# A change to a kernel

A Trainium2 kernel in Tile for eight cores. Each change is traced through the code before it is run; then its result is given, and at the end why.

## The inputs

From the reference program:

~~~python
kernel_name = 'mk_prb_d1_jaxref_r8_6be1d0'
_drawn_inputs = setup_float32
def setup_float32(seed: int=0):
    np.random.seed(seed)
    _w = jnp.asarray
    def _L0_attn_setup():
        import jax, jax.numpy as jnp
        import numpy as np
        import math
        HIDDEN = 128
        HEADS = 16
        HEAD_DIM = HIDDEN // HEADS
        B, S = (2, 256)
        def _xavier(key, shape):
            fan_in, fan_out = (shape[1], shape[0])
            limit = math.sqrt(6.0 / (fan_in + fan_out))
            return jax.random.uniform(key, shape, jnp.float32, -limit, limit)
        key = jax.random.key(0)
        ks = jax.random.split(key, 5)
        x = jax.random.normal(ks[0], (B, S, HIDDEN), jnp.float32)
        Wq = _xavier(ks[1], (HIDDEN, HIDDEN))
        Wk = _xavier(ks[2], (HIDDEN, HIDDEN))
        Wv = _xavier(ks[3], (HIDDEN, HIDDEN))
        Wo = _xavier(ks[4], (HIDDEN, HIDDEN))
        bq = jnp.zeros((HIDDEN,), jnp.float32)
        bk = jnp.zeros((HIDDEN,), jnp.float32)
        bv = jnp.zeros((HIDDEN,), jnp.float32)
        bo = jnp.zeros((HIDDEN,), jnp.float32)
        return {'x': x, 'Wq': Wq, 'bq': bq, 'Wk': Wk, 'bk': bk, 'Wv': Wv, 'bv': bv, 'Wo': Wo, 'bo': bo}
    _L0_attn_in = _L0_attn_setup()
    def _L0_ffn_setup():
        import jax, jax.numpy as jnp
        import numpy as np
        key = jax.random.key(0)
        k1, k2, k3 = jax.random.split(key, 3)
        B, T, D, E = (4, 256, 128, 8)
        x = jax.random.normal(k1, (B, T, D), dtype=jnp.float32)
        gate_w = jax.random.normal(k2, (E, D), dtype=jnp.float32) * (1.0 / np.sqrt(D))
        bound = float(np.sqrt(6.0 / (D + D)))
        We = jax.random.uniform(k3, (E, D, D), dtype=jnp.float32, minval=-bound, maxval=bound)
        return {'x': x, 'gate_w': gate_w, 'We': We}
    _L0_ffn_in = _L0_ffn_setup()
    _d = {'L0_attn_x': _L0_attn_in['x'], 'L0_attn_Wq': _L0_attn_in['Wq'], 'L0_attn_bq': _L0_attn_in['bq'], 'L0_attn_Wk': _L0_attn_in['Wk'], 'L0_attn_bk': _L0_attn_in['bk'], 'L0_attn_Wv': _L0_attn_in['Wv'], 'L0_attn_bv': _L0_attn_in['bv'], 'L0_attn_Wo': _L0_attn_in['Wo'], 'L0_attn_bo': _L0_attn_in['bo'], 'L0_ffn_gate_w': _L0_ffn_in['gate_w'], 'L0_ffn_We': _L0_ffn_in['We']}
    _x0 = _d['L0_attn_x']
    _d['L0_attn_x'] = jax.random.normal(jax.random.fold_in(jax.random.key(0), 1), (32, 256, 128), dtype=_x0.dtype)
    del _x0
    return _d
def setup_float32(seed=0):
    import zlib
    import numpy as np
    out = dict(_drawn_inputs(seed))
    spreads = {'L0_attn_bq': (0.0, 0.582),
     'L0_attn_bk': (0.0, 0.8),
     'L0_attn_bv': (0.0, 0.1),
     'L0_attn_bo': (0.0, 0.1)}
    factors = {}
    for name, (base, spread) in spreads.items():
        noise = np.random.default_rng([zlib.crc32(name.encode()), seed]).standard_normal(out[name].shape)
        drawn = base * np.exp(spread * noise) if base else spread * noise
        out[name] = jnp.asarray(drawn.astype(out[name].dtype))
    for name, factor in factors.items():
        out[name] = (out[name] * factor).astype(out[name].dtype)
    return out
def setup_inputs():
    return {k: jnp.asarray(v).astype(jnp.bfloat16) for k, v in setup_float32(0).items()}
~~~

## The kernel

This version passes the check below.

~~~python
import numpy as np
import ml_dtypes
from concourse import mybir
import concourse.bass as bass
from concourse.libnrt import (
    PhysicalAddress,
    get_dma_mask_from_physical,
    logical_to_physical_core_id,
)
BF = mybir.dt.bfloat16
F32 = mybir.dt.float32
AF = mybir.ActivationFunctionType
OP = mybir.AluOpType
AX = mybir.AxisListType
NEG = -1e30
def input_shard_spec():
    return {"L0_attn_x": (("core_a", "core_b", "hbm"), None, None)}
def bc(ap, axis, n):
    ap = ap.unsqueeze(axis)
    shape = list(ap.shape)
    shape[axis] = n
    return ap.to_broadcast(shape)
def constants():
    p = np.arange(128)
    ident = np.eye(128)
    r = p % 32
    col = np.arange(128)
    maskl = (r[:, None] == (col % 32)[None, :]).astype(np.float64)
    nat = 2 * (r % 16) + r // 16
    maskr = np.where(nat[:, None] > nat[None, 0:32], NEG, 0.0)
    kmask = ((p[:, None] % 32) // 8 == np.arange(128)[None, :] // 32).astype(np.float64)
    vmask = (p[:, None] // 32 == np.arange(4)[None, :]).astype(np.float64)
    selbo = np.zeros((128, 128))
    selbo[9, :] = 1.0
    ones = np.ones((128, 128))
    parts = dict(ident=ident, maskl=maskl, maskr=maskr, kmask=kmask,
                 vmask=vmask, selbo=selbo, ones=ones)
    off, o = {}, 0
    for k, v in parts.items():
        off[k] = (o, o + v.shape[1])
        o += v.shape[1]
    blob = np.concatenate(list(parts.values()), axis=1).astype(ml_dtypes.bfloat16)
    return blob, off
CHUNKS = [[0, 4], [1, 3], [2, 5, 6, 7]]
PIECES = {0: [(0, 128)], 1: [(32, 32), (64, 64)], 2: [(64, 64)], 3: [(96, 32)]}
def kernel(tc, ins, outs):
    nc = tc.nc
    x = ins["L0_attn_x"]
    out = outs[0]
    blob, off = constants()
    blob_d = nc.inline_tensor(blob.view(np.uint8), name="cblob").bitcast(BF)
    NB = blob.shape[1]
    scale = float(1.0 / np.sqrt(8.0))
    nc.scalar.preload_act_table_set("natural_log_exp_and_others")
    wscr = nc.dram_tensor("wscr", [64, 128], BF)
    with tc.sbuf_pool(name="sb", bufs=1) as sb, tc.sbuf_pool(name="eb", bufs=4) as eb, \
            tc.psum_pool(name="ps", bufs=1) as ps:
        def T(shape, dt, name):
            return sb.tile(shape, dt, name=name)
        xt = T([128, 4, 2, 128], BF, "xt")
        cb = T([128, NB], BF, "cb")
        rows = T([10, 128], BF, "rows")
        w4 = T([128, 4, 128], BF, "w4")
        we = T([128, 8, 128], BF, "we")
        C = {k: cb[:, a:b] for k, (a, b) in off.items()}
        rowsA = T([2, 128], BF, "rowsA")
        def xload(b0, b1):
            nc.sync.dma_start(out=xt[:, b0:b1].rearrange("p b t d -> p b (t d)"),
                              in_=x[b0:b1].rearrange("b (p t) d -> p b (t d)", t=2))
        def wload(i, n):
            nc.sync.dma_start(out=w4[:, i], in_=ins["L0_attn_" + n][:, :])
        xload(0, 1)
        nc.sync.dma_start(out=cb[:], in_=blob_d[:, :])
        wload(0, "Wq")
        wload(1, "Wk")
        for i, n in enumerate(["bq", "bk"]):
            nc.sync.dma_start(out=rowsA[i:i + 1, :], in_=ins["L0_attn_" + n][:].unsqueeze(0))
        xload(1, 4)
        nc.gpsimd.dma_start(out=rows[0:8, :], in_=ins["L0_ffn_gate_w"][:, :])
        for i, n in enumerate(["bv", "bo"]):
            nc.gpsimd.dma_start(out=rows[8 + i:9 + i, :], in_=ins["L0_attn_" + n][:].unsqueeze(0))
        wload(2, "Wv")
        wload(3, "Wo")
        nc.sync.dma_start(out=we[:], in_=ins["L0_ffn_We"][:, :, :].rearrange("e d m -> d e m"))
        SA = ps.tile([128, 3, 512], F32, name="SA")
        SB = ps.tile([128, 2, 512], F32, name="SB")
        AV = ps.tile([128, 2, 4, 4, 9], F32, name="AV")
        MI = ps.tile([128, 512], F32, name="MI")
        FV = ps.tile([128, 512], F32, name="FV")
        MIb = MI[:].bitcast(BF).rearrange("p (a b) -> p a b", b=128)
        FVb = FV[:].bitcast(BF).rearrange("p (a b) -> p a b", b=128)
        SBb = SB[:].rearrange("p a b -> p (a b)").bitcast(BF).rearrange("p (a b) -> p a b", b=128)
        stats = T([128, 8, 6], F32, "stats")
        mv = T([128, 8, 2], F32, "mv")
        lnv = T([128, 8], F32, "lnv")
        rstd = T([128, 8], F32, "rstd")
        epsc = T([128, 1], F32, "epsc")
        nc.vector.memset(epsc[:], 1e-5)
        xn = T([128, 8, 128], BF, "xn")
        xT = T([128, 8, 128], BF, "xT")
        xnT = T([128, 4, 8, 2, 16], BF, "xnT")
        wT = T([128, 4, 128], BF, "wT")
        gT = T([128, 8], BF, "gT")
        bT = T([128, 4], F32, "bT")
        bqs = T([128, 1], F32, "bqs")
        bvb = T([128, 128], BF, "bvb")
        QT = T([128, 4, 256], BF, "QT")
        KT = T([128, 4, 8, 32], BF, "KT")
        Kz = T([128, 4, 8, 128], BF, "Kz")
        Vc = T([128, 4, 32, 9], BF, "Vc")
        Vx = T([128, 4, 32, 4, 9], BF, "Vx")
        vm = T([128, 4], F32, "vm")
        at = T([128, 4, 2, 128], BF, "at")
        attnT = T([128, 4, 256], BF, "attnT")
        rec = T([128, 4, 2, 16], F32, "rec")
        xc = T([128, 4, 256], F32, "xc")
        cbc = T([128, 128], F32, "cbc")
        wbt = T([128, 8, 8, 128], BF, "wbt")
        xs = T([128, 8, 8, 128], BF, "xs")
        yo = T([128, 4, 256], BF, "yo")
        recv = T([128, 8, 4, 256], BF, "recv")
        mm = nc.tensor.matmul
        def ln(b):
            for t in range(2):
                i = 2 * b + t
                nc.vector.bn_stats(stats[:, i], xt[:, b, t])
                nc.vector.bn_aggr(mv[:, i], stats[:, i])
            s = slice(2 * b, 2 * b + 2)
            nc.scalar.activation(lnv[:, s], mv[:, s, 1], AF.Ln, bias=epsc[:], scale=1.0)
            nc.scalar.activation(rstd[:, s], lnv[:, s], AF.Exp, scale=-0.5)
            for t in range(2):
                i = 2 * b + t
                nc.vector.tensor_scalar(xn[:, i], xt[:, b, t], mv[:, i, 0:1], rstd[:, i:i + 1],
                                        OP.subtract, OP.mult)
        def xTrans(b):
            for t in range(2):
                nc.tensor.transpose(FVb[:, t], xt[:, b, t], C["ident"])
            nc.scalar.activation(xT[:, 2 * b:2 * b + 2], FVb[:, 0:2], AF.Copy)
        def xnTrans(b):
            for t in range(2):
                nc.tensor.transpose(MIb[:, t], xn[:, 2 * b + t], C["ident"])
            nc.vector.tensor_copy(xnT[:, b].rearrange("d k t p -> d t k p"),
                                  MIb[:, 0:2].rearrange("d t (k p) -> d t k p", p=16))
        def wqk():
            for i in range(2):
                nc.tensor.transpose(SBb[:, i], w4[:, i], C["ident"])
            nc.scalar.activation(wT[:, 0:2], SBb[:, 0:2], AF.Copy)
            nc.tensor.transpose(SBb[:, 8, 0:2], rowsA[:], C["ident"][0:2, 0:2])
            nc.vector.tensor_copy(bT[:, 0:2], SBb[:, 8, 0:2])
            nc.vector.tensor_scalar(bqs[:], bT[:, 0:1], scale, None, OP.mult)
        def wvo():
            for i in range(2, 4):
                nc.tensor.transpose(SBb[:, i], w4[:, i], C["ident"])
            nc.scalar.activation(wT[:, 2:4], SBb[:, 2:4], AF.Copy)
            nc.gpsimd.memset(Vc[:, :, :, 8:9], 1.0)
            nc.vector.tensor_copy(vm[:], C["vmask"])
        def wgate():
            nc.tensor.transpose(FVb[:, 7, 0:10], rows[:], C["ident"][0:10, 0:10])
            nc.vector.tensor_copy(gT[:], FVb[:, 7, 0:8])
            nc.vector.tensor_copy(bT[:, 2:4], FVb[:, 7, 8:10])
        def qk(b):
            r = xnT[:, b].rearrange("d k t p -> d (k t p)")
            mm(MI[:, 0:256], lhsT=wT[:, 0], rhs=r, start=True, stop=True)
            mm(MI[:, 256:512], lhsT=wT[:, 1], rhs=r, start=True, stop=True)
            nc.vector.tensor_scalar(KT[:, b].rearrange("d k p -> d (k p)"), MI[:, 256:512],
                                    bT[:, 1:2], None, OP.add)
            nc.scalar.activation(QT[:, b], MI[:, 0:256], AF.Identity, bias=bqs[:], scale=scale)
            nc.vector.tensor_tensor(Kz[:, b].rearrange("p k (j c) -> p k j c", j=4), bc(KT[:, b], 2, 4),
                                    bc(C["kmask"].rearrange("p (j c) -> p j c", j=4), 1, 8), OP.mult)
        def vproj(b):
            wv = wT[:, 2].rearrange("d (s j e) -> d j s e", s=4, j=4)
            for kb in range(8):
                l = xnT[:, b, kb].rearrange("d t p -> d (t p)")
                for j in range(4):
                    mm(MI[32 * j:32 * j + 32, 32 * kb:32 * kb + 32], lhsT=l, rhs=wv[:, j],
                       start=(kb == 0), stop=(kb == 7), skip_group_check=True)
            nc.vector.tensor_copy(Vc[:, b, :, 0:8], MI[:, 0:256].rearrange("p (a e) -> p a e", e=8))
            for j in range(4):
                nc.gpsimd.tensor_scalar(Vx[:, b, :, j], Vc[:, b], vm[:, j:j + 1], 1.0, OP.mult, OP.mult)
        def gates():
            for i in range(8):
                mm(FV[:, 128 + 8 * i:136 + 8 * i], lhsT=xT[:, i], rhs=gT[:], start=(i == 0), stop=(i == 7),
                   skip_group_check=True)
            mm(FV[:, 192:200], lhsT=C["ones"], rhs=gT[:], start=False, stop=True, skip_group_check=True)
            z0 = T([128, 8, 8], F32, "z0")
            G = T([128, 8], F32, "G")
            nc.vector.tensor_copy(z0[:], FV[:, 128:192])
            nc.vector.tensor_copy(G[:], FV[:, 192:200])
            mg = T([128, 8, 8], F32, "mg")
            v1 = T([128, 8], F32, "v1")
            v2 = T([128, 8], F32, "v2")
            eq = T([128, 8, 8], F32, "eq")
            z2 = T([128, 8, 8], F32, "z2")
            sel = T([128, 8, 8], F32, "sel")
            ez = T([128, 8, 8], F32, "ez")
            sm = T([128, 8], F32, "sm")
            rs = T([128, 8], F32, "rs")
            wb = T([128, 8, 8], BF, "wb")
            V = nc.vector
            V.tensor_tensor(mg[:], bc(mv[:, :, 0], 2, 8), bc(G[:], 1, 8), OP.mult)
            V.tensor_tensor(z0[:], z0[:], mg[:], OP.subtract)
            V.tensor_reduce(v1[:], z0[:], AX.X, OP.max)
            V.tensor_tensor(z0[:], z0[:], bc(v1[:], 2, 8), OP.subtract)
            V.tensor_scalar(eq[:], z0[:], 0.0, -3e38, OP.is_ge, OP.mult)
            V.tensor_tensor(z2[:], z0[:], eq[:], OP.add)
            V.tensor_reduce(v2[:], z2[:], AX.X, OP.max)
            V.tensor_tensor(sel[:], z0[:], bc(v2[:], 2, 8), OP.is_ge)
            V.tensor_tensor(z0[:], z0[:], bc(rstd[:], 2, 8), OP.mult)
            nc.scalar.activation(ez[:], z0[:], AF.Exp)
            V.tensor_tensor(ez[:], ez[:], sel[:], OP.mult)
            V.tensor_reduce(sm[:], ez[:], AX.X, OP.add)
            V.reciprocal(rs[:], sm[:])
            V.tensor_tensor(wb[:], ez[:], bc(rs[:], 2, 8), OP.mult)
            nc.tensor.transpose(FVb[0:64, 6], wb[:].rearrange("p a e -> p (a e)"), C["ident"])
            wts = T([64, 128], BF, "wts")
            V.tensor_copy(wts[:], FVb[0:64, 6])
            nc.sync.dma_start(out=wscr[:, :], in_=wts[:])
            for h in range(4):
                nc.sync.dma_start(
                    out=wbt[:, 2 * h:2 * h + 2].rearrange("p a e q -> p (a e q)"),
                    in_=wscr[16 * h:16 * h + 16, :].rearrange("a q -> (a q)").partition_broadcast(128))
        def xscale(b):
            for i in (2 * b, 2 * b + 1):
                eng = nc.vector if i % 4 != 3 else nc.gpsimd
                eng.tensor_tensor(xs[:, i].rearrange("d e (k p) -> d e k p", p=16),
                                        bc(xnT[:, i // 2, :, i % 2], 1, 8),
                                        wbt[:, i].rearrange("d e (k p) -> d e k p", p=16), OP.mult)
        def resid():
            nc.vector.tensor_copy(bvb[:], bT[:, 2:3].to_broadcast([128, 128]))
            mm(FV[:, 256:384], lhsT=bvb[:], rhs=wT[:, 3], start=True, stop=False)
            mm(FV[:, 256:384], lhsT=C["selbo"][0:10, :], rhs=rows[:], start=False, stop=True)
            nc.vector.tensor_copy(cbc[:], FV[:, 256:384])
            for b in range(4):
                nc.gpsimd.tensor_tensor(xc[:, b].rearrange("p (t d) -> p t d", t=2), xt[:, b],
                                        bc(cbc[:], 1, 2), OP.add)
        def fill(g, chunks):
            st = (SA, SB)[g % 2]
            m = len(chunks)
            os_ = [0] * m
            depth = max(len(CHUNKS[c]) for (_, c, _) in chunks)
            for n in range(depth):
                for i, (b, c, s) in enumerate(chunks):
                    if n >= len(CHUNKS[c]):
                        continue
                    kb = CHUNKS[c][n]
                    W = 256 - 32 * kb
                    R = slice(32 * s, 32 * s + 32)
                    mm(st[:, i, os_[i]:os_[i] + W], lhsT=Kz[R, b, kb], rhs=QT[R, b, 32 * kb:256],
                       start=(n == 0), stop=False, skip_group_check=True)
                for i, (b, c, s) in enumerate(chunks):
                    if n >= len(CHUNKS[c]):
                        continue
                    R = slice(32 * s, 32 * s + 32)
                    mm(st[:, i, os_[i]:os_[i] + 32], lhsT=C["maskl"][R, :], rhs=C["maskr"][R, :],
                       start=False, stop=True, skip_group_check=True)
                    os_[i] += 256 - 32 * CHUNKS[c][n]
            e = eb.tile([128, 3, 384], BF, name="e")
            nc.scalar.activation(e[:, 0:m], st[:, 0:m, 0:384], AF.Exp)
            return e
        def av(chunk, ei):
            b, c, s = chunk
            o = 0
            for kb in CHUNKS[c]:
                for qb in range(kb, 8):
                    p0 = 32 * (qb % 4)
                    q = o + 32 * (qb - kb)
                    mm(AV[p0:p0 + 32, qb // 4, s], lhsT=ei[:, q:q + 32], rhs=Vx[:, b, 4 * kb + s],
                       start=(s == 0 and kb == 0 and qb < 4), stop=False, skip_group_check=True)
                o += 256 - 32 * kb
        def norm(b):
            a = AV[:].rearrange("p t s j e -> p t (s j) e")
            nc.vector.reciprocal(rec[:, b], a[:, :, :, 8])
            for t in range(2):
                nc.vector.tensor_tensor(at[:, b, t].rearrange("p (h e) -> p h e", e=8), a[:, t, :, 0:8],
                                        bc(rec[:, b, t], 2, 8), OP.mult)
        def attnt(b):
            for t in range(2):
                nc.tensor.transpose(MIb[:, t], at[:, b, t], C["ident"])
            nc.vector.tensor_copy(attnT[:, b].rearrange("d (t k p) -> d k t p", t=2, p=16),
                                  MIb[:, 0:2].rearrange("d a (k t p) -> d (a k) t p", t=2, p=16))
        def ffn(b):
            for t in range(2):
                i = 2 * b + t
                o = FV[:, 256 + 128 * t:384 + 128 * t]
                for e in range(8):
                    mm(o, lhsT=xs[:, i, e], rhs=we[:, e], start=(t == 0 and e == 0), stop=False,
                       skip_group_check=True)
        def wo(b):
            for t in range(2):
                o = FV[:, 256 + 128 * t:384 + 128 * t]
                mm(o, lhsT=attnT[:, b, 128 * t:128 * t + 128], rhs=wT[:, 3],
                   start=False, stop=True, skip_group_check=True)
            nc.vector.tensor_tensor(yo[:, b], FV[:, 256:512], xc[:, b], OP.add)
        with tc.collective(replica_groups=[list(range(8))], shared_outs=[recv[:]], sems=4) as cc:
            ln(0)
            wqk()
            xnTrans(0)
            qk(0)
            wvo()
            vproj(0)
            xTrans(0)
            for b in range(1, 4):
                ln(b)
                xTrans(b)
            stream = [(b, c, s) for b in range(4) for c in range(3) for s in range(4)]
            fills, i = [], 0
            while i < 48:
                m = 3 if len(fills) % 2 == 0 else 2
                fills.append(stream[i:i + m])
                i += m
            pend = []
            left = [12] * 4
            def drain(pend):
                for ch, ei in pend:
                    av(ch, ei)
                    b = ch[0]
                    left[b] -= 1
                    if left[b] == 0:
                        norm(b)
                        ffn(b)
                        attnt(b)
                        wo(b)
            for g, ch in enumerate(fills):
                e = fill(g, ch)
                if any(c[1:] == (0, 0) for c in ch):
                    b = ch[0][0]
                    b = [c[0] for c in ch if c[1:] == (0, 0)][0]
                    if b < 3:
                        xnTrans(b + 1)
                        qk(b + 1)
                        vproj(b + 1)
                drain(pend)
                pend = [(c, e[:, i]) for i, c in enumerate(ch)]
                if g == 0:
                    wgate()
                    gates()
                    resid()
                if g in (4, 8, 12, 16):
                    xscale(g // 4 - 1)
            drain(pend)
            ov = out[:, :, :].rearrange("(r b) (p t) d -> p r b (t d)", b=4, t=2)
            for arm in tc.SwitchCoreId([mybir.EngineType.Pool, mybir.EngineType.SP], n=256):
                rank = arm.logical % 8
                me = logical_to_physical_core_id(arm.logical, arm.node_id_4)
                base = arm.logical - rank
                root = logical_to_physical_core_id(base, arm.node_id_4)
                pa = PhysicalAddress.from_phys(root, node_id=arm.node_id_4)
                if rank == 0:
                    masks = [get_dma_mask_from_physical(
                        logical_to_physical_core_id(base + r, arm.node_id_4), root) for r in range(1, 8)]
                    total = sum(bin(m).count("1") for m in masks)
                    cc.wait_entry_barrier(synchronizes=[recv[:]])
                    for b in range(4):
                        nc.sync.dma_start(out=ov[:, 0, b], in_=yo[:, b])
                        cc.wait_inc(cc.sems[b], total, acquire=[recv[:, 1:8, b]])
                        nc.sync.dma_start(out=ov[:, 1:8, b], in_=recv[:, 1:8, b])
                else:
                    mask = get_dma_mask_from_physical(me, root)
                    for b in range(4):
                        cc.remote_dma(recv[:, rank, b], yo[:, b], remote_sem=cc.sems[b], pid=pa.pnc,
                                      routing_id=pa.rid, dma_engine_mask=mask)
~~~

## The check

Each version is built for the chip and then run in the instruction-level simulator with its race detector on. The run must end, and the outputs must be finite and agree with the reference within bounds. A version can fail by a data race, a semaphore race, a deadlock, NaN or inf, wrong values, a read of memory that it has not written, or a refusal by the build. The simulator fills memory that was never written with NaN and refuses most reads of bytes that still belong to an earlier tile. Tile gives a tile its slot at its first write; tiles of one tag take their slots in the order in which the code first writes them, while other ready work may be reordered; a deadlock over slots is found when the kernel is built.

## Change 1, to the kernel above

~~~diff
--- before.py
+++ after.py
@@ -31,7 +31,7 @@
     kmask = ((p[:, None] % 32) // 8 == np.arange(128)[None, :] // 32).astype(np.float64)
     vmask = (p[:, None] // 32 == np.arange(4)[None, :]).astype(np.float64)
     selbo = np.zeros((128, 128))
-    selbo[9, :] = 1.0
+    selbo[8, :] = 1.0
     ones = np.ones((128, 128))
     parts = dict(ident=ident, maskl=maskl, maskr=maskr, kmask=kmask,
                  vmask=vmask, selbo=selbo, ones=ones)
@@ -53,35 +53,35 @@
     scale = float(1.0 / np.sqrt(8.0))
     nc.scalar.preload_act_table_set("natural_log_exp_and_others")
     wscr = nc.dram_tensor("wscr", [64, 128], BF)
-    with tc.sbuf_pool(name="sb", bufs=1) as sb, tc.sbuf_pool(name="eb", bufs=4) as eb, \
+    with tc.sbuf_pool(name="sb", bufs=1) as sb, tc.sbuf_pool(name="eb", bufs=6) as eb, \
             tc.psum_pool(name="ps", bufs=1) as ps:
         def T(shape, dt, name):
             return sb.tile(shape, dt, name=name)
         xt = T([128, 4, 2, 128], BF, "xt")
         cb = T([128, NB], BF, "cb")
-        rows = T([10, 128], BF, "rows")
+        rows = T([9, 128], BF, "rows")
         w4 = T([128, 4, 128], BF, "w4")
         we = T([128, 8, 128], BF, "we")
         C = {k: cb[:, a:b] for k, (a, b) in off.items()}
-        rowsA = T([2, 128], BF, "rowsA")
+        bcol = T([128, 4], BF, "bcol")
         def xload(b0, b1):
             nc.sync.dma_start(out=xt[:, b0:b1].rearrange("p b t d -> p b (t d)"),
                               in_=x[b0:b1].rearrange("b (p t) d -> p b (t d)", t=2))
         def wload(i, n):
             nc.sync.dma_start(out=w4[:, i], in_=ins["L0_attn_" + n][:, :])
+        for i, n in enumerate(["bq", "bk"]):
+            nc.gpsimd.dma_start(out=bcol[:, i:i + 1], in_=ins["L0_attn_" + n][:].unsqueeze(1))
         xload(0, 1)
         nc.sync.dma_start(out=cb[:], in_=blob_d[:, :])
+        wload(1, "Wk")
         wload(0, "Wq")
-        wload(1, "Wk")
-        for i, n in enumerate(["bq", "bk"]):
-            nc.sync.dma_start(out=rowsA[i:i + 1, :], in_=ins["L0_attn_" + n][:].unsqueeze(0))
         xload(1, 4)
-        nc.gpsimd.dma_start(out=rows[0:8, :], in_=ins["L0_ffn_gate_w"][:, :])
-        for i, n in enumerate(["bv", "bo"]):
-            nc.gpsimd.dma_start(out=rows[8 + i:9 + i, :], in_=ins["L0_attn_" + n][:].unsqueeze(0))
         wload(2, "Wv")
+        nc.sync.dma_start(out=rows[0:8, :], in_=ins["L0_ffn_gate_w"][:, :])
         wload(3, "Wo")
         nc.sync.dma_start(out=we[:], in_=ins["L0_ffn_We"][:, :, :].rearrange("e d m -> d e m"))
+        nc.gpsimd.dma_start(out=bcol[:, 2:3], in_=ins["L0_attn_bv"][:].unsqueeze(1))
+        nc.gpsimd.dma_start(out=rows[8:9, :], in_=ins["L0_attn_bo"][:].unsqueeze(0))
         SA = ps.tile([128, 3, 512], F32, name="SA")
         SB = ps.tile([128, 2, 512], F32, name="SB")
         AV = ps.tile([128, 2, 4, 4, 9], F32, name="AV")
@@ -95,7 +95,6 @@
         lnv = T([128, 8], F32, "lnv")
         rstd = T([128, 8], F32, "rstd")
         epsc = T([128, 1], F32, "epsc")
-        nc.vector.memset(epsc[:], 1e-5)
         xn = T([128, 8, 128], BF, "xn")
         xT = T([128, 8, 128], BF, "xT")
         xnT = T([128, 4, 8, 2, 16], BF, "xnT")
@@ -120,53 +119,52 @@
         yo = T([128, 4, 256], BF, "yo")
         recv = T([128, 8, 4, 256], BF, "recv")
         mm = nc.tensor.matmul
-        def ln(b):
-            for t in range(2):
-                i = 2 * b + t
-                nc.vector.bn_stats(stats[:, i], xt[:, b, t])
-                nc.vector.bn_aggr(mv[:, i], stats[:, i])
-            s = slice(2 * b, 2 * b + 2)
+        def ln_stats(b):
+            for t in range(2):
+                nc.vector.bn_stats(stats[:, 2 * b + t], xt[:, b, t])
+            for t in range(2):
+                nc.vector.bn_aggr(mv[:, 2 * b + t], stats[:, 2 * b + t])
+        def ln_rstd(b0, b1):
+            s = slice(2 * b0, 2 * b1)
             nc.scalar.activation(lnv[:, s], mv[:, s, 1], AF.Ln, bias=epsc[:], scale=1.0)
             nc.scalar.activation(rstd[:, s], lnv[:, s], AF.Exp, scale=-0.5)
-            for t in range(2):
-                i = 2 * b + t
-                nc.vector.tensor_scalar(xn[:, i], xt[:, b, t], mv[:, i, 0:1], rstd[:, i:i + 1],
+        def ln_xn(b):
+            for i in (2 * b, 2 * b + 1):
+                nc.vector.tensor_scalar(xn[:, i], xt[:, b, i % 2], mv[:, i, 0:1], rstd[:, i:i + 1],
                                         OP.subtract, OP.mult)
-        def xTrans(b):
-            for t in range(2):
-                nc.tensor.transpose(FVb[:, t], xt[:, b, t], C["ident"])
-            nc.scalar.activation(xT[:, 2 * b:2 * b + 2], FVb[:, 0:2], AF.Copy)
+        def xTrans(b0, b1):
+            n = 2 * (b1 - b0)
+            for i in range(n):
+                nc.tensor.transpose(FVb[:, i], xt[:, b0 + i // 2, i % 2], C["ident"])
+            nc.scalar.activation(xT[:, 2 * b0:2 * b1], FVb[:, 0:n], AF.Copy)
         def xnTrans(b):
             for t in range(2):
                 nc.tensor.transpose(MIb[:, t], xn[:, 2 * b + t], C["ident"])
             nc.vector.tensor_copy(xnT[:, b].rearrange("d k t p -> d t k p"),
                                   MIb[:, 0:2].rearrange("d t (k p) -> d t k p", p=16))
-        def wqk():
-            for i in range(2):
-                nc.tensor.transpose(SBb[:, i], w4[:, i], C["ident"])
-            nc.scalar.activation(wT[:, 0:2], SBb[:, 0:2], AF.Copy)
-            nc.tensor.transpose(SBb[:, 8, 0:2], rowsA[:], C["ident"][0:2, 0:2])
-            nc.vector.tensor_copy(bT[:, 0:2], SBb[:, 8, 0:2])
+        def wtr(i, j):
+            for k in range(i, j):
+                nc.tensor.transpose(SBb[:, k], w4[:, k], C["ident"])
+        def wev(i, j):
+            nc.scalar.activation(wT[:, i:j], SBb[:, i:j], AF.Copy)
+        def bias():
+            nc.vector.tensor_copy(bT[:, 0:2], bcol[:, 0:2])
             nc.vector.tensor_scalar(bqs[:], bT[:, 0:1], scale, None, OP.mult)
-        def wvo():
-            for i in range(2, 4):
-                nc.tensor.transpose(SBb[:, i], w4[:, i], C["ident"])
-            nc.scalar.activation(wT[:, 2:4], SBb[:, 2:4], AF.Copy)
-            nc.gpsimd.memset(Vc[:, :, :, 8:9], 1.0)
-            nc.vector.tensor_copy(vm[:], C["vmask"])
         def wgate():
-            nc.tensor.transpose(FVb[:, 7, 0:10], rows[:], C["ident"][0:10, 0:10])
+            nc.tensor.transpose(FVb[:, 7, 0:8], rows[0:8, :], C["ident"][0:8, 0:8])
             nc.vector.tensor_copy(gT[:], FVb[:, 7, 0:8])
-            nc.vector.tensor_copy(bT[:, 2:4], FVb[:, 7, 8:10])
-        def qk(b):
+        def qk(b, split=False):
             r = xnT[:, b].rearrange("d k t p -> d (k t p)")
+            mm(MI[:, 256:512], lhsT=wT[:, 1], rhs=r, start=True, stop=True)
             mm(MI[:, 0:256], lhsT=wT[:, 0], rhs=r, start=True, stop=True)
-            mm(MI[:, 256:512], lhsT=wT[:, 1], rhs=r, start=True, stop=True)
             nc.vector.tensor_scalar(KT[:, b].rearrange("d k p -> d (k p)"), MI[:, 256:512],
                                     bT[:, 1:2], None, OP.add)
             nc.scalar.activation(QT[:, b], MI[:, 0:256], AF.Identity, bias=bqs[:], scale=scale)
-            nc.vector.tensor_tensor(Kz[:, b].rearrange("p k (j c) -> p k j c", j=4), bc(KT[:, b], 2, 4),
-                                    bc(C["kmask"].rearrange("p (j c) -> p j c", j=4), 1, 8), OP.mult)
+            kz = Kz[:, b].rearrange("p k (j c) -> p k j c", j=4)
+            km = C["kmask"].rearrange("p (j c) -> p j c", j=4)
+            for ks in ([slice(0, 8, 4), slice(1, 4), slice(5, 8)] if split else [slice(0, 8)]):
+                n = len(range(8)[ks])
+                nc.vector.tensor_tensor(kz[:, ks], bc(KT[:, b, ks], 2, 4), bc(km, 1, n), OP.mult)
         def vproj(b):
             wv = wT[:, 2].rearrange("d (s j e) -> d j s e", s=4, j=4)
             for kb in range(8):
@@ -177,14 +175,14 @@
             nc.vector.tensor_copy(Vc[:, b, :, 0:8], MI[:, 0:256].rearrange("p (a e) -> p a e", e=8))
             for j in range(4):
                 nc.gpsimd.tensor_scalar(Vx[:, b, :, j], Vc[:, b], vm[:, j:j + 1], 1.0, OP.mult, OP.mult)
-        def gates():
+        def gates_mm():
             for i in range(8):
                 mm(FV[:, 128 + 8 * i:136 + 8 * i], lhsT=xT[:, i], rhs=gT[:], start=(i == 0), stop=(i == 7),
                    skip_group_check=True)
             mm(FV[:, 192:200], lhsT=C["ones"], rhs=gT[:], start=False, stop=True, skip_group_check=True)
+        def gates():
             z0 = T([128, 8, 8], F32, "z0")
             G = T([128, 8], F32, "G")
-            nc.vector.tensor_copy(z0[:], FV[:, 128:192])
             nc.vector.tensor_copy(G[:], FV[:, 192:200])
             mg = T([128, 8, 8], F32, "mg")
             v1 = T([128, 8], F32, "v1")
@@ -198,7 +196,7 @@
             wb = T([128, 8, 8], BF, "wb")
             V = nc.vector
             V.tensor_tensor(mg[:], bc(mv[:, :, 0], 2, 8), bc(G[:], 1, 8), OP.mult)
-            V.tensor_tensor(z0[:], z0[:], mg[:], OP.subtract)
+            V.tensor_tensor(z0[:], FV[:, 128:192].rearrange("p (a e) -> p a e", e=8), mg[:], OP.subtract)
             V.tensor_reduce(v1[:], z0[:], AX.X, OP.max)
             V.tensor_tensor(z0[:], z0[:], bc(v1[:], 2, 8), OP.subtract)
             V.tensor_scalar(eq[:], z0[:], 0.0, -3e38, OP.is_ge, OP.mult)
@@ -211,6 +209,11 @@
             V.tensor_reduce(sm[:], ez[:], AX.X, OP.add)
             V.reciprocal(rs[:], sm[:])
             V.tensor_tensor(wb[:], ez[:], bc(rs[:], 2, 8), OP.mult)
+            self_wb.append(wb)
+        self_wb = []
+        def wtrans():
+            wb = self_wb[0]
+            V = nc.vector
             nc.tensor.transpose(FVb[0:64, 6], wb[:].rearrange("p a e -> p (a e)"), C["ident"])
             wts = T([64, 128], BF, "wts")
             V.tensor_copy(wts[:], FVb[0:64, 6])
@@ -226,14 +229,14 @@
                                         bc(xnT[:, i // 2, :, i % 2], 1, 8),
                                         wbt[:, i].rearrange("d e (k p) -> d e k p", p=16), OP.mult)
         def resid():
-            nc.vector.tensor_copy(bvb[:], bT[:, 2:3].to_broadcast([128, 128]))
+            nc.vector.tensor_copy(bvb[:], bcol[:, 2:3].to_broadcast([128, 128]))
             mm(FV[:, 256:384], lhsT=bvb[:], rhs=wT[:, 3], start=True, stop=False)
-            mm(FV[:, 256:384], lhsT=C["selbo"][0:10, :], rhs=rows[:], start=False, stop=True)
+            mm(FV[:, 256:384], lhsT=C["selbo"][0:9, :], rhs=rows[:], start=False, stop=True)
             nc.vector.tensor_copy(cbc[:], FV[:, 256:384])
             for b in range(4):
                 nc.gpsimd.tensor_tensor(xc[:, b].rearrange("p (t d) -> p t d", t=2), xt[:, b],
                                         bc(cbc[:], 1, 2), OP.add)
-        def fill(g, chunks):
+        def fill_mm(g, chunks):
             st = (SA, SB)[g % 2]
             m = len(chunks)
             os_ = [0] * m
@@ -254,9 +257,12 @@
                     mm(st[:, i, os_[i]:os_[i] + 32], lhsT=C["maskl"][R, :], rhs=C["maskr"][R, :],
                        start=False, stop=True, skip_group_check=True)
                     os_[i] += 256 - 32 * CHUNKS[c][n]
-            e = eb.tile([128, 3, 384], BF, name="e")
-            nc.scalar.activation(e[:, 0:m], st[:, 0:m, 0:384], AF.Exp)
-            return e
+            return None
+        def fill_exp(g, chunks, es):
+            st = (SA, SB)[g % 2]
+            m = len(chunks)
+            es[g] = eb.tile([128, 3, 384], BF, name="e")
+            nc.scalar.activation(es[g][:, 0:m], st[:, 0:m, 0:384], AF.Exp)
         def av(chunk, ei):
             b, c, s = chunk
             o = 0
@@ -291,53 +297,86 @@
                 mm(o, lhsT=attnT[:, b, 128 * t:128 * t + 128], rhs=wT[:, 3],
                    start=False, stop=True, skip_group_check=True)
             nc.vector.tensor_tensor(yo[:, b], FV[:, 256:512], xc[:, b], OP.add)
+        stream = [(b, c, s) for b in range(4) for c in range(3) for s in range(4)]
+        fills, i = [], 0
+        while i < 48:
+            m = 3 if len(fills) % 2 == 0 else 2
+            fills.append(stream[i:i + m])
+            i += m
+        es = {}
+        hold = []
+        left = [12] * 4
+        done = []
+        def flush():
+            while hold:
+                ch, ei = hold[0]
+                if ch[0] > 0 and left[ch[0] - 1] == 0 and (ch[0] - 1) not in done:
+                    return
+                hold.pop(0)
+                av(ch, ei)
+                left[ch[0]] -= 1
+        def finish_norm():
+            for b in range(4):
+                if left[b] == 0 and b not in done:
+                    norm(b)
+                    done.append(b)
+        BG = {
+            0: [lambda: xnTrans(1), lambda: (wgate(), gates_mm())],
+            1: [lambda: qk(1), gates],
+            2: [lambda: vproj(1), lambda: (ln_stats(2), ln_stats(3), ln_rstd(2, 4))],
+            3: [resid, lambda: (ln_xn(2), ln_xn(3)), wtrans],
+            4: [lambda: xnTrans(2)],
+            5: [lambda: qk(2)],
+            6: [lambda: vproj(2)],
+            7: [lambda: attnt(0)],
+            8: [lambda: xnTrans(3)],
+            9: [lambda: qk(3)],
+            10: [lambda: vproj(3), lambda: xscale(0)],
+            11: [lambda: xscale(1)],
+            12: [lambda: attnt(1), lambda: ffn(0), lambda: xscale(2)],
+            13: [lambda: wo(0), lambda: xscale(3)],
+            14: [lambda: ffn(1), lambda: wo(1)],
+            16: [lambda: ffn(2), lambda: attnt(2)],
+            17: [lambda: wo(2)],
+            18: [lambda: ffn(3)],
+        }
         with tc.collective(replica_groups=[list(range(8))], shared_outs=[recv[:]], sems=4) as cc:
-            ln(0)
-            wqk()
-            xnTrans(0)
-            qk(0)
-            wvo()
-            vproj(0)
-            xTrans(0)
-            for b in range(1, 4):
-                ln(b)
-                xTrans(b)
-            stream = [(b, c, s) for b in range(4) for c in range(3) for s in range(4)]
-            fills, i = [], 0
-            while i < 48:
-                m = 3 if len(fills) % 2 == 0 else 2
-                fills.append(stream[i:i + m])
-                i += m
-            pend = []
-            left = [12] * 4
-            def drain(pend):
-                for ch, ei in pend:
-                    av(ch, ei)
-                    b = ch[0]
-                    left[b] -= 1
-                    if left[b] == 0:
-                        norm(b)
-                        ffn(b)
-                        attnt(b)
-                        wo(b)
-            for g, ch in enumerate(fills):
-                e = fill(g, ch)
-                if any(c[1:] == (0, 0) for c in ch):
-                    b = ch[0][0]
-                    b = [c[0] for c in ch if c[1:] == (0, 0)][0]
-                    if b < 3:
-                        xnTrans(b + 1)
-                        qk(b + 1)
-                        vproj(b + 1)
-                drain(pend)
-                pend = [(c, e[:, i]) for i, c in enumerate(ch)]
-                if g == 0:
-                    wgate()
-                    gates()
-                    resid()
-                if g in (4, 8, 12, 16):
-                    xscale(g // 4 - 1)
-            drain(pend)
+            with tc.manual_schedule():
+                nc.vector.memset(epsc[:], 1e-5)
+                nc.gpsimd.memset(Vc[:, :, :, 8:9], 1.0)
+                ln_stats(0)
+                ln_rstd(0, 1)
+                xTrans(0, 1)
+                wtr(0, 2)
+                ln_xn(0)
+                bias()
+                nc.vector.tensor_copy(vm[:], C["vmask"])
+                xnTrans(0)
+                wev(0, 2)
+                qk(0, True)
+                xTrans(1, 4)
+                ln_stats(1)
+                fill_mm(0, fills[0])
+                wtr(2, 4)
+                wev(2, 4)
+                ln_rstd(1, 2)
+                ln_xn(1)
+                vproj(0)
+                for g, ch in enumerate(fills):
+                    fill_exp(g, ch, es)
+                    if g + 1 < len(fills):
+                        fill_mm(g + 1, fills[g + 1])
+                    finish_norm()
+                    if g > 0:
+                        hold.extend((c, es[g - 1][:, i]) for i, c in enumerate(fills[g - 1]))
+                        flush()
+                    for fn in BG.get(g, []):
+                        fn()
+                hold.extend((c, es[len(fills) - 1][:, i]) for i, c in enumerate(fills[-1]))
+                flush()
+                finish_norm()
+                attnt(3)
+                wo(3)
             ov = out[:, :, :].rearrange("(r b) (p t) d -> p r b (t d)", b=4, t=2)
             for arm in tc.SwitchCoreId([mybir.EngineType.Pool, mybir.EngineType.SP], n=256):
                 rank = arm.logical % 8
~~~

### Trace

1. The diff, hunk by hunk.
- `selbo` gets its ones in row 8 instead of 9.
- `eb` goes from 4 to 6 slots. `rows` shrinks to [9, 128]. `rowsA` is replaced by `bcol` [128, 4] BF. The DMAs are reordered: bq, bk and bv go into columns of `bcol`, and bo into `rows[8:9]`.
- The memset of `epsc` moves into the collective block.
- `ln` splits into `ln_stats`, `ln_rstd`, `ln_xn`. `xTrans` takes a range (FVb slots 0 to 5). `wqk`/`wvo` become `wtr`, `wev`, `bias`. `wgate` transposes 8 rows. `qk` does K first and can split the Kz product.
- `gates` splits into `gates_mm`, `gates`, `wtrans` (FV bank, FVb slot 6), with `wb` passed by a list.
- `resid` reads `bcol` and 9 rows. `fill` splits into `fill_mm` and `fill_exp`.
- The main loop is replaced by `tc.manual_schedule()` with a table `BG` of background work, a `hold` list, `finish_norm` and `flush`.

2. Biases. `C["selbo"][0:9, :]` with ones in row 8 against `rows[:]` (9 partitions) gives bo on each output row, and `rows[8:9, :]` is loaded from bo. `bias()` reads `bcol[:, 0:2]`, filled by two DMAs, and `resid` reads `bcol[:, 2:3]`, filled from bv. Column 3 of `bcol` is never written and never read. `bT[:, 2:4]` is no longer written; its only reader was the old `resid`. These close.

3. `wgate` uses `rows[0:8, :]` with an 8 by 8 identity and fills `FVb[:, 7, 0:8]`, which is all that `gT` reads. This closes.

4. Kz split. The slices `slice(0, 8, 4)`, `slice(1, 4)`, `slice(5, 8)` give {0,4}, {1,2,3}, {5,6,7}: all 8 blocks once, with n = 2, 3, 3 matching the broadcasts. This closes.

5. FV bank. `xTrans(1, 4)` writes FVb 0 to 5, bytes 0 to 1535, and is copied out before `gates_mm`. `gates_mm` starts with `start=(i == 0)` at columns 128 to 135, which clears the bits of the bank, so later columns overwrite, including 192:200 with `start=False`; the Trainium skill's PSUM page states that clearing leaves data alone. Between `gates_mm` at g=0 and `gates` at g=1 nothing else writes FV. `resid` then uses columns 256:384 and `wtrans` FVb 6. The direct operand `FV[:, 128:192]` is one PSUM input beside SBUF `mg`, which is legal on VectorE. The bank use closes.

6. `hold` and the slots. The fills hold 3, 2, 3, 2 ... chunks, 19 fills in all. Batch 0 ends with chunk 11 in fill 4 (chunks 10 to 12). At g=5 `flush` pops 10 and 11, `left[0]` becomes 0, and chunk 12 waits since `(ch[0] - 1) not in done`. At g=6 `finish_norm` runs `norm(0)`, then `flush` resumes. At most about three `es` tiles are live against 6 slots. Batch 1 ends in fill 9: flushed at g=10, norm at g=11, `attnt(1)` at 12. Batch 2 ends in fill 14: flushed at 15, norm at 16, and `attnt(2)` comes later in the same trip. Batch 3 ends after the loop. No cycle over slots appears.

7. Projections before their readers. Chunk 12 is in fill 4, whose `fill_mm` is emitted at g=3; `qk(1)` is at g=1. Chunk 24 is in fill 9, emitted at g=8; `qk(2)` is at g=5. Chunk 36 is in fill 14, emitted at g=13; `qk(3)` is at g=9. `vproj(1)`, `vproj(2)`, `vproj(3)` at 2, 6, 10 precede the first `av` of each batch. `xnTrans(2)` at 4 follows `ln_xn(2)` at 3. These close.

8. Statistics. Who writes `mv` and `rstd`, and when? `ln_stats(b)` writes `mv[:, 2b]` and `mv[:, 2b+1]` by `bn_aggr`, and `ln_rstd(b0, b1)` writes `rstd[:, 2*b0:2*b1]`. Before the loop the calls are `ln_stats(0)`, `ln_rstd(0, 1)`, `ln_stats(1)`, `ln_rstd(1, 2)`. So entries 0 to 3 of both are written.
Entries 4 to 7 come from `2: [lambda: vproj(1), lambda: (ln_stats(2), ln_stats(3), ln_rstd(2, 4))]`, run at g=2.

9. Who reads them? `1: [lambda: qk(1), gates]` runs `gates` at g=1. It issues `V.tensor_tensor(mg[:], bc(mv[:, :, 0], 2, 8), bc(G[:], 1, 8), OP.mult)`, over all eight entries, and later `V.tensor_tensor(z0[:], z0[:], bc(rstd[:], 2, 8), OP.mult)`, again over all eight. In program order both precede the first write of `mv[:, 4:8]` and `rstd[:, 4:8]`.

10. Could the scheduler move `ln_stats(2)` ahead? A read traced before a write makes the write wait for the read, so the dependency itself fixes the wrong order. The read and the `bn_aggr` writes are both VectorE instructions. The old code ran `ln(b)` for b = 1 to 3 before the loop and so before `gates`; no other write fills these entries. `sb` has one slot per name, and no earlier writer of those bytes is printed. So at the `mg` instruction half of `mv[:, :, 0]` is memory never written, which the simulator holds as NaN. Were it let through, `mg`, `z0`, `wb` and then `xs` for batches 2 and 3 would be NaN too.

11. Remaining places. `epsc` is memset before the first `ln_rstd`, and `Vc[:, :, :, 8:9]` before `vproj(0)`. `vm` is copied before `vproj(0)`. `wT[:, 2:4]` is evacuated before `vproj(0)` and `resid`. For FV in the tail, `ffn(0)` at 12, `wo(0)` at 13, `ffn(1)` and `wo(1)` at 14, `ffn(2)` at 16, `wo(2)` at 17, `ffn(3)` at 18, `wo(3)` at the end alternate correctly. `xscale(0..3)` at 10 to 13 precede their `ffn`.

12. Weighing. One fault was found, and it is certain on every schedule: `gates` at g=1 reads `mv[:, 4:8, 0]` and `rstd[:, 4:8]`, first written at g=2. It is met at the `mg` multiplication, early in the run. The cause is a read of unwritten memory; NaN on the way is the same event under another name and ranks second. No race, slot cycle or certain refusal by the build was found ahead of it. The forecast is a failure by an unwritten read.

Verdict before the run: it reads memory that it has not written, or goes out of bounds (chance of passing: 3 in 100).

### Result

The version read memory that it had not written, or went out of bounds.

~~~text
concourse.bass_interp.WorkerFailure: Worker process crashed during simulation: 1 (exit code 1), 2 (exit code 1), 3 (exit code 1), 4 (exit code 1), 5 (exit code 1), 6 (exit code 1), 7 (exit code 1), 8 (exit code 1)
Worker 1 raised RuntimeError: Attempt to read data for sbuf tensor mv_129 (id: 13) accessed memory that's partially uninitialized
(The other workers' errors are in this exception's `raised`, and on stderr.)
~~~

## Trying a fix

Steps 8 to 10 of the trace already found this fault. The message names `mv_129` as partially uninitialized: `gates` at g=1 reads all eight entries, and entries 4 to 7 are first written at g=2. `gates` has to follow `ln_rstd(2, 4)`, which also covers `rstd`.

~~~diff
--- before.py
+++ after.py
@@ -323,6 +323,6 @@
         BG = {
             0: [lambda: xnTrans(1), lambda: (wgate(), gates_mm())],
-            1: [lambda: qk(1), gates],
-            2: [lambda: vproj(1), lambda: (ln_stats(2), ln_stats(3), ln_rstd(2, 4))],
+            1: [lambda: qk(1)],
+            2: [lambda: vproj(1), lambda: (ln_stats(2), ln_stats(3), ln_rstd(2, 4)), gates],
             3: [resid, lambda: (ln_xn(2), ln_xn(3)), wtrans],
             4: [lambda: xnTrans(2)],
~~~

At g=2 `gates` now follows the calls that fill entries 4 to 7 of `mv` and `rstd`. Its FV columns 128 to 199 stay untouched until then, because `resid` and `wtrans` come at g=3, and `wb` is appended before `wtrans` takes it. No tile or slot is added. The remaining risk is a second fault in the new schedule that the early stop hid; the order of the AV, MI and FV uses was recounted and closes. Chance of passing: 88 in 100.

The patched version passed the check.

The pass confirms the cause: with `gates` placed after `ln_rstd(2, 4)`, no unwritten read is left. The pass is the simulator's, since the patched version was not run on a chip. The patch cures the fault and adds no wait beyond what the data need. It gives up the place of `gates` one trip before the statistics of batches 2 and 3, and keeps the rest of the change. No other place needs mending.

## Why change 1 failed

The rule comes from the check and the message: a VectorE read of SBUF bytes not yet written, as here of `mv`, is refused. The message gives no instruction; by elimination it is the `mg` multiplication, since the only other readers of `mv`, in `ln_rstd` and `ln_xn`, take entries already written.

On a chip (not run) `gates` would, in the printed order, take leftover bytes as means and scales for batches 2 and 3, so their routing weights would be wrong. In the original kernel `ln(b)` for b = 1 to 3 ran before the loop and protected the read.

The trace in hindsight. Steps 8 to 10 decided it, and they hold. The failing run does not separately settle `rstd`, which is read after the refused `mv`; in the patched version the one move of `gates` puts both reads after their writes. There `gates` reads the FV bank at g=2, still ahead of `resid` and `wtrans` at g=3. That order and step 6's slot count are consistent with the pass.

To carry over. When a preparation loop is split into deferred background steps, list for each consumer the slices that it reads, as `gates` reads all eight entries of `mv` and `rstd`, and the place at which each slice is first written; the consumer must come after all of them.
